# A change to a kernel

A Trainium2 kernel in raw Bass. Each change is traced through the code before it is run; then its result is given, and at the end why.

## The inputs

From the reference program:

~~~python
kernel_name = 'mk_cond_resid_d2_seqx_r4_969e3c'
~~~

The reference program's inputs, by name, type and shape:

~~~text
x: float32 [2, 1024, 256]
fside_Bx8_0: float32 [2, 8]
condB_sharedgateprob: float32 [2]
itok_B_0_2: int32 [2]
L0_cond_Wg: float32 [8, 256, 1024]
L0_cond_Wu: float32 [8, 256, 1024]
L0_cond_Wd: float32 [8, 1024, 256]
L0_cond_Sg: float32 [256, 1024]
L0_cond_Su: float32 [256, 1024]
L0_cond_Sd: float32 [1024, 256]
L1_cond_W1: float32 [256, 64]
L1_cond_b1: float32 [64]
L1_cond_v: float32 [64]
~~~

## The kernel

This version passes the check below. Parts that the changes do not touch are left out, as marked.

~~~python
from contextlib import ExitStack
from math import prod
import concourse.bass as bass
from concourse import mybir
F32 = mybir.dt.float32
F32R = mybir.dt.float32r
I32 = mybir.dt.int32
ALU = mybir.AluOpType
ACT = mybir.ActivationFunctionType
AX_X = mybir.AxisListType.X
P = 128
BANK = 512
# ... lines 13 to 16 left out
def cond_resid_kernel(nc, x, fside, shared_gate, prompt_type, Wg, Wu, Wd, Sg, Su, Sd, W1, b1, v, out):
    B, S, D = x.shape
# ... lines 19 to 21 left out
    NT = S // BANK
# ... lines 23 to 25 left out
    PAIR = 2
    LAG = 2
    HB = LAG + 1
    WR = 3
# ... lines 30 to 41 left out
    NU = len(uses)
# ... lines 43 to 49 left out
    round_at = {n - WR: n for n in range(WR, NU)}
    x_dram = x.rearrange("b (h j p) d -> b h p j d", p=P, j=PIECE)
    out_dram = out.rearrange("b (h j p) d -> b h p j d", p=P, j=PIECE)
    with ExitStack() as ctx:
# ... lines 54 to 95 left out
        for t in range(NT):
# ... lines 97 to 124 left out
        assert NT * A == P
        W1_sb = sb("W1_sb", [P, KD, 3 * A])
        b1_sb = sb("b1_sb", [P, 1])
        v_sb = sb("v_sb", [P, NT])
# ... lines 129 to 132 left out
        before = sb("before", [P, P])
        after = sb("after", [P, P])
# ... lines 135 to 192 left out
        acc_of = [banks(f"acc_of{t}", KD) for t in range(NT)]
        acc = [[acc_of[t][:, d, :] for t in range(NT)] for d in range(KD)]
# ... lines 195 to 208 left out
        gate_step = sem("gate_step")
# ... lines 210 to 245 left out
        h_done = [sem(f"h_done{t}") for t in range(NT)]
        h_hi_done = [sem(f"h_hi_done{t}") for t in range(NT)]
        h_split = [sem(f"h_split{t}") for t in range(NT)]
        down_done = [sem(f"down_done{t}") for t in range(NT)]
        acc_read = [sem(f"acc_read{t}") for t in range(NT)]
# ... lines 251 to 310 left out
        ROW = [ps[:, 0:P] for ps in (g_ps, acc[0][NT - 1])]
        BLK = [ps[:, 0:NJ] for ps in (e_ps, acc[1][NT - 1])]
        MAXB = [[e_ps, e_ps], [acc[d][NT - 1] for d in range(KD)]]
# ... lines 314 to 338 left out
        CONST_STEPS = 1 + 2 * NT + 2 + 4 + 2 + 1 + 3 + 1 + 1 + 1 + 1 + 6 + 3 + 3 + B * (2 + 4 + 6 + 3)
# ... lines 340 to 378 left out
        def _(sp):
            for i in range(0, NJ // PIECE, NT):
# ... lines 381 to 393 left out
            for t in range(NT):
# ... lines 395 to 440 left out
        def _(pool):
# ... lines 442 to 468 left out
            def split_d(n):
                if n == 0:
                    pool.wait_ge(staged_d[0], 16)
                own = slice(n * KD, (n + 1) * KD)
                hi, lo = wd[:, 0, 0, own, :], wd[:, 0, 1, own, :]
                nc.gpsimd.tensor_tensor(hi, raw_d[0][:, own, :], zero[:, 0:1].unsqueeze(2).broadcast_to([P, KD, P]),
                                        ALU.add).then_inc(d_hi_done, 1)
                pool.wait_ge(d_hi_done, n + 1)
                nc.gpsimd.tensor_tensor(lo, raw_d[0][:, own, :], hi.bitcast(F32), ALU.subtract).then_inc(d_split, 1)
# ... lines 478 to 510 left out
                pool.wait_ge(staged_g[s], 16)
                pool.wait_ge(staged_u[s], 16)
                combine(s, slice(P, PAIR * P))
            def edges():
                for m, sign in ((before, 1), (after, -1)):
                    const(nc.gpsimd.affine_select(out=m[:], in_=ones[:], compare_op=ALU.is_gt, fill=0.0, base=0,
                                                  pattern=[[sign, P]], channel_multiplier=-sign))
                const(nc.gpsimd.iota(lane_i[:], pattern=[[0, 1]], base=0, channel_multiplier=1))
                const(nc.gpsimd.iota(to_i[:], pattern=[[1, NJ]], base=0, channel_multiplier=0))
                const(nc.gpsimd.tensor_copy(lane[:], lane_i[:]))
                const(nc.gpsimd.tensor_copy(to[:], to_i[:]))
            def lanes():
                for at in LANES[1:]:
                    const(nc.gpsimd.tensor_scalar(lane[at:at + LANE, :], lane[at:at + LANE, :], -float(at), None, ALU.add))
                const(nc.gpsimd.tensor_scalar(lane_used[:], lane[:], float(NJ), None, ALU.is_lt))
                for m, compare in ((blk_before, ALU.is_gt), (blk_after, ALU.is_lt), (blk_same, ALU.is_equal)):
                    const(nc.gpsimd.tensor_scalar(m[:], to[:], lane[:, 0:1], lane_used[:, 0:1], compare, ALU.mult))
            def blanks():
                const(nc.gpsimd.affine_select(out=eye[:], in_=ones[:, 0:NJ * NJ].rearrange("p (i j) -> p i j", j=NJ),
                                              compare_op=ALU.is_equal, fill=0.0, base=0,
                                              pattern=[[1, NJ], [-1, NJ]], channel_multiplier=0))
                const(nc.gpsimd.memset(score_col[:], 0.0))
                for side in range(NT):
                    const(nc.gpsimd.memset(W1_sb[:, :, 2 * side * A:(2 * side + 1) * A], 0.0))
                    const(nc.gpsimd.memset(v_sb[(1 - side) * A:(2 - side) * A, side:side + 1], 0.0))
                const(nc.gpsimd.iota(pos_i[:], pattern=[[P, NJ]], base=0, channel_multiplier=1))
                const(nc.gpsimd.tensor_copy(pos[:], pos_i[:]))
            def flags():
                pool.wait_ge(l1_loaded, (2 + 2 * NT) * 16)
                const(nc.gpsimd.tensor_copy(ptype[:], ptype_i[:]))
                const(nc.gpsimd.tensor_scalar(is_pre[:], ptype[:], 0.0, None, ALU.is_equal))
                const(nc.gpsimd.tensor_scalar(is_post[:], ptype[:], 1.0, None, ALU.is_equal))
                const(nc.gpsimd.tensor_scalar(w_before[:], is_post[:], -1.0, 1.0, ALU.mult, ALU.add))
                const(nc.gpsimd.tensor_scalar(w_after[:], is_pre[:], -1.0, 1.0, ALU.mult, ALU.add))
                const(nc.gpsimd.tensor_tensor(w_self[:], is_pre[:], is_post[:], ALU.add))
            def biases():
                for flag, w in ((f_before, w_before), (f_after, w_after), (f_self, w_self)):
                    const(nc.gpsimd.tensor_scalar(flag[:], w[:], 1.0, -NEG_INF, ALU.subtract, ALU.mult))
                const(nc.gpsimd.tensor_tensor(cnt_slope[:], w_before[:], w_after[:], ALU.subtract))
                const(nc.gpsimd.tensor_scalar(cnt_rest[:], w_after[:], float(S - 1), None, ALU.mult))
                const(nc.gpsimd.tensor_tensor(cnt_rest[:], cnt_rest[:], w_self[:], ALU.add))
            def mask_of(b):
                one = slice(b, b + 1)
                const(nc.gpsimd.tensor_scalar(cnt[:, b, :], pos[:], cnt_slope[:, one], cnt_rest[:, one],
                                              ALU.mult, ALU.add))
                const(nc.gpsimd.tensor_scalar(mask[:, b, :], ident[:], w_self[:, one], None, ALU.mult))
                for m, w in ((before, w_before), (after, w_after)):
                    const(nc.gpsimd.tensor_scalar(mask_part[:], m[:], w[:, one], None, ALU.mult))
                    const(nc.gpsimd.tensor_tensor(mask[:, b, :], mask[:, b, :], mask_part[:], ALU.add))
            def block_masks(b):
                one = slice(b, b + 1)
                for m, one_way, other_way in ((blk_mask, blk_before, blk_after), (blk_mask_to, blk_after, blk_before)):
                    const(nc.gpsimd.tensor_scalar(m[:, b, :], one_way[:], w_before[:, one], None, ALU.mult))
                    const(nc.gpsimd.tensor_scalar(blk_part[:], other_way[:], w_after[:, one], None, ALU.mult))
                    const(nc.gpsimd.tensor_tensor(m[:, b, :], m[:, b, :], blk_part[:], ALU.add))
            def mask_ends(b):
                for m in (mask[:, b, :], blk_mask[:, b, :], blk_mask_to[:, b, :]):
                    const(nc.gpsimd.tensor_scalar(m, m, 1.0, -NEG_INF, ALU.subtract, ALU.mult))
            def make_gates():
                pool.wait_ge(gates_loaded, 2 * 16)
                nc.gpsimd.tensor_scalar(sg_rest[:], sg[:], -1.0, 1.0, ALU.mult, ALU.add).then_inc(gate_step, 1)
                nc.gpsimd.tensor_copy(gates[:, :, E:NEXP], sg[:].unsqueeze(2)).then_inc(gate_step, 1)
                pool.wait_ge(gate_step, 2)
                nc.gpsimd.tensor_tensor(gates[:, :, 0:E], probs[:], sg_rest[:].unsqueeze(2).broadcast_to([P, B, E]),
                                        ALU.mult).then_inc(gate_step, 1)
            combine_pair(0)
            for n in range(NU):
                if n % PAIR == 0 and n + PAIR < NU:
# ... lines 579 to 591 stand in the diff
                        rest_d(k)
                    if k >= 1:
                        rest_td(k - 1)
                elif k >= 0:
                    sums_d(k)
            last = NU // PAIR - 1
            rest_d(last)
            rest_td(last - 1)
            sums_d(last)
            rest_td(last)
            def rest_carry(b, n):
                half, rows = slice(n * BANK, (n + 1) * BANK), slice(LANES[2], LANES[2] + LANE)
                pool.wait_ge(carry_rounded, b * NT + n + 1)
                nc.gpsimd.tensor_tensor(carry_r[b][rows, half], carry[b][rows, half],
                                        carry_r[b][rows, half].bitcast(F32), ALU.subtract).then_inc(carry_done, 1)
            def sums_h(p):
                i = NU + p * PAIR
                pool.wait_ge(h_done[1], i + 1)
                pool.wait_ge(h_done[0], i + 1)
                if p:
                    pool.wait_ge(c_split["s2"], p)
                    pool.wait_ge(sum_made["s4"], p)
                nc.gpsimd.tensor_tensor(s3[:], a_own[:], a21[p % 2][:], ALU.subtract).then_inc(sum_made["s3"], 1)
                pool.wait_ge(sum_made["s3"], p + 1)
                pool.wait_ge(h_done[1], i + 2)
                nc.gpsimd.tensor_tensor(a21[p % 2][:], a21[p % 2][:], a_own[:], ALU.add).then_inc(sum_made["s1"], 1)
                pool.wait_ge(c_split["s3"], p + 1)
                nc.gpsimd.tensor_tensor(s3[:], a_own[:], s3[:], ALU.subtract).then_inc(sum_made["s2"], 1)
                pool.wait_ge(sum_made["s2"], p + 1)
                pool.wait_ge(h_done[0], i + 2)
                pool.wait_ge(c_split["a12"], p + 1)
                nc.gpsimd.tensor_tensor(a12[:], a12[:], s3[:], ALU.subtract).then_inc(sum_made["s4"], 1)
            def join():
                joins = [0]
                def joined_to(d, t, src):
                    dst = xT[:, 1, d, t * BANK:(t + 1) * BANK]
                    joins[0] += 1
                    nc.gpsimd.tensor_tensor(dst, dst, src, ALU.add).then_inc(joined, 1)
                    pool.wait_ge(joined, joins[0])
                pool.wait_ge(emptied, LAST_TURN - FIRST_TURN)
                joined_to(1, 0, xT[:, 1, 1, BANK:2 * BANK])
                pool.wait_ge(res_step, 1)
                joined_to(1, 0, res[:])
                pool.wait_ge(res_step, 2)
                joined_to(1, 1, p7_sb[:])
            for b in range(B):
                pool.wait_ge(p_done[3], end_of_b[b] + 1)
                nc.gpsimd.memset(x1[b][:, :, D:XA], 1.0).then_inc(x1_ones, 1)
                nc.gpsimd.memset(e_diag[b][:].bitcast(F32), 0.0).then_inc(diag_zeroed, 1)
                if b == 0:
                    for p in range(SPS):
                        sums_h(p)
                        if p in range(1, 12):
                            pool.wait_ge(sum_made["s4"], p + 1)
                        if p == 1:
                            edges()
                        elif p == 2:
                            lanes()
                        elif p == 3:
                            blanks()
                        elif p == 4:
                            flags()
                        elif p == 5:
                            biases()
                        elif p in (6, 9):
                            mask_of(p // 8)
                        elif p in (7, 10):
                            block_masks(p // 8)
# ... lines 660 to 671 left out
            for b in range(B):
                for n in range(NT):
                    if b * NT + n:
                        pool.wait_ge(carry_done, b * NT + n)
                    rest_carry(b, n)
        @block.scalar
        def _(act):
# ... lines 679 to 683 left out
            def copy_xT(b, *blocks):
                for t, k in blocks:
                    act.wait_ge(xT_done, (b * NT + t) * KD + k + 1)
                    nc.scalar.activation(xT[:, b, k, t * BANK:(t + 1) * BANK], acc[k][t][:],
                                         ACT.Copy).then_inc(xT_copied, 1)
            def round_x(b, q):
# ... lines 690 to 693 left out
                else:
                    act.wait_ge(x_turned, BLOCK[q][1] * NT + BLOCK[q][0] + 1)
                nc.scalar.activation(xs_hi[b][:, XQ[q], :], x_source(b, q), ACT.Copy).then_inc(xs_hi_done[b], 1)
            def round_w(n):
                act.wait_ge(t_step, 3 * (n // PAIR + 2 if n >= PAIR else n + 1))
                if n >= WR:
                    act.wait_ge(p_done[3], n - WR + 1)
                    act.wait_ge(wq_stored[n % WR], n // WR * 16)
                s, j = n // PAIR % RAWS, n % PAIR
                part = slice(2 if n == 1 else 0, NP)
                nc.scalar.activation(weights(n)[0][:, part, :], raw[:, s, 1 + part.start:8, j * P:(j + 1) * P],
                                     ACT.Copy).then_inc(gu_hi_done, 1)
# ... lines 706 to 716 left out
            def seed(i):
                act.wait_ge(p_done[1], i + 1)
                if i >= NU + 2:
                    act.wait_ge(h_done[0], i - 1)
# ... lines 721 to 725 left out
            def gate_first(i):
                act.wait_ge(p_done[2], i + 1)
                if i >= 2:
                    act.wait_ge(h_done[0], i - 1)
                nc.scalar.activation(silu0[:, i % 2, :], g_ps[:], ACT.Silu).then_inc(silu0_done, 1)
            def keep_p7(i):
                act.wait_ge(p_done[7], i + 1)
                if i:
                    act.wait_ge(up1_done, i)
                nc.scalar.activation(p7_sb[:], e_ps[:], ACT.Copy).then_inc(p7_copied, 1)
            def keep_v(i):
                act.wait_ge(p_done[6], i + 1)
                if i:
                    act.wait_ge(gate1_done, i)
                nc.scalar.activation(v_part[:], v_ps[i % 2][:], ACT.Copy).then_inc(v_copied, 1)
            def gate_second(i):
                act.wait_ge(gate1_done, i + 1)
                if i:
                    act.wait_ge(h_done[1], i)
                nc.scalar.activation(silu1[:], gate1[:], ACT.Silu).then_inc(silu1_done, 1)
            def round_h(t, i):
                act.wait_ge(h_done[t], i + 1)
                if i >= HB:
                    act.wait_ge(down_done[t], i - HB + 1)
                nc.scalar.activation(h_hi[t][:, i % HB, :], h_of(t, i), ACT.Copy).then_inc(h_hi_done[t], 1)
            def round_c(q, p):
# ... lines 752 to 762 left out
                if q == "a11":
                    act.wait_ge(h_done[0], i + 1)
                    src = a_own
                elif q == "a12":
                    act.wait_ge(h_done[0], i + 2)
                    src = a12
                elif q == "a22":
                    act.wait_ge(h_done[1], i + 2)
                    src = a_own
                elif p == SPS:
                    act.wait_ge(h_done[1], i + 1)
# ... lines 774 to 799 left out
                                         X1[b][n][:].rearrange("p (j d) -> p j d", d=D),
                                         ACT.Copy).then_inc(x1_copied, 1)
            def exp_blocks(b):
                act.wait_ge(dve_l1, DVE_L1["earg", b])
                nc.scalar.activation(e_blk[:, b, :], e_blk[:, b, :], ACT.Exp).then_inc(e_done, 1)
            def copy_sum(b):
                act.wait_ge(sum_done, b + 1)
                nc.scalar.activation(blk_sum[:, b, :], SUM[b], ACT.Copy).then_inc(sum_rounded, 1)
            def exp_carry(b, blocks):
                act.wait_ge(dve_l1, DVE_L1["bias", b])
                for j in blocks:
                    n, at = j * P // BANK, slice(j * P % BANK, j * P % BANK + P)
                    src = carry[b][:, j * P:(j + 1) * P]
                    if b == 0:
                        act.wait_ge(max_copied, n + 1)
                    else:
                        act.wait_ge(max_done, b * NT + n + 1)
                        src = MAXB[b][n][:, at]
                    nc.scalar.activation(carry[b][:, j * P:(j + 1) * P], src, ACT.Exp,
                                         bias=carry_bias[:, b, j:j + 1]).then_inc(carry_exp, 1)
            def round_carry(b, n):
                half = slice(n * BANK, (n + 1) * BANK)
                act.wait_ge(carry_exp, b * NJ + (n + 1) * BANK // P)
                act.wait_ge(max_done, (b + 1) * NT)
                nc.scalar.activation(carry_r[b][:, half], carry[b][:, half], ACT.Copy).then_inc(carry_rounded, 1)
            def exp_probs(b, blocks):
                act.wait_ge(col_ready, b + 1)
                for j in blocks:
                    act.wait_ge(dve_l1, DVE_L1[f"parg{j * P // BANK}", b])
                    nc.scalar.activation(probT[b][:, j, :], probT[b][:, j, :], ACT.Exp,
                                         bias=score_col[:, b, j:j + 1]).then_inc(prob_done, 1)
            def first_bank(k):
                if k == 0:
                    tanh(0)
                elif k == 1:
                    copy_col(0)
                elif k == 2:
                    copy_x1(0, 0)
                elif k == 4:
                    copy_x1(0, 3)
                elif k in (6, 7):
                    copy_max(k - 6)
            def second_bank(k):
                if k == 1:
                    copy_row(0)
                elif k in (2, 3):
                    copy_x1(0, k - 1)
            round_x(0, 1)
            round_x(0, 2)
            act.wait_ge(xs_split[0], 1)
            copy_xT(0, BLOCK[1])
            copy_xT(0, BLOCK[4])
            act.wait_ge(xs_split[0], 2)
            copy_xT(0, BLOCK[2])
            seed(0)
            round_x(0, 4)
            round_x(0, 7)
            act.wait_ge(staged_g[0], 16)
            nc.scalar.activation(weights(1)[0][:, 0:2, :], raw[:, 0, 1:3, P:PAIR * P], ACT.Copy).then_inc(gu1_hi_done, 1)
            gate_first(0)
            round_x(0, 6)
            act.wait_ge(s_done[0], SQ[6] + 1)
            round_x(0, 5)
            keep_p7(0)
            round_x(0, 3)
            keep_v(0)
            round_w(1)
# ... lines 867 to 882 stand in the diff
                    round_x(1, q)
                if i % PAIR:
                    round_td(i // PAIR)
                elif i:
                    round_d(i // PAIR)
            def even(i, p):
                if p:
                    round_c("s1", p - 1)
                    round_c("s2", p - 1)
                seed(i + 1)
                gate_second(i)
                first_bank(L1_STEP.get(i))
                if p:
                    round_c("s4", p - 1)
                gate_first(i + 1)
                if p == SPS:
                    round_c("s3", p)
                keep_p7(i + 1)
                round_c("a11", p)
                keep_v(i + 1)
                second_bank(L1_STEP.get(i))
            def odd(i, p):
                if p < SPS:
                    round_c("s3", p)
                if i + 1 < NG:
                    seed(i + 1)
                if p == SPS:
                    act.wait_ge(c_used["a11"], SPS)
                    nc.scalar.activation(res[:], P_BANK["a11"], ACT.Copy).then_inc(p1_kept, 1)
                gate_second(i)
                if i + 1 < NG:
                    gate_first(i + 1)
                round_c("a22", p)
                if i + 1 < NG:
                    keep_p7(i + 1)
                round_c("a12", p)
                if i + 1 < NG:
                    keep_v(i + 1)
            for p in range(SPS + 1):
                even(NU + p * PAIR, p)
                odd(NU + p * PAIR + 1, p)
            exp_blocks(0)
            exp_carry(0, range(NJ))
            for n in range(NT):
                round_carry(0, n)
            exp_probs(0, range(NJ))
            tanh(1)
            copy_x1(1, 0)
            copy_col(1)
            copy_row(1)
            copy_x1(1, 1)
            copy_sum(0)
            copy_x1(1, 2, 3)
            exp_blocks(1)
            halves = [range(n * BANK // P, (n + 1) * BANK // P) for n in range(NT)]
            for blocks in halves:
                exp_carry(1, blocks)
            round_carry(1, 0)
            exp_probs(1, halves[0])
            round_carry(1, 1)
            exp_probs(1, halves[1][:HEAD])
            copy_sum(1)
            exp_probs(1, halves[1][HEAD:])
        @block.vector
        def _(dve):
            nc.vector.memset(blank[:].bitcast(F32), 0.0).then_inc(blank_ready, 1)
            def half_of(b, t, k):
                return xT[:, b, k, t * BANK:(t + 1) * BANK]
            def combine_x(b, q):
                a11, a12, a21, a22 = (half_of(b, t, k) for t in range(NT) for k in range(KD))
                if b:
                    dve.wait_ge(xs_split[0], NP)
                    dve.wait_ge(x_turned, KD * NT)
                dst = sum_of(b, q)
                if q == 5:
                    ins = nc.vector.scalar_tensor_tensor(out=dst, in0=a21 if b else acc[0][1][:], scalar=-1.0, in1=a22,
                                                         op0=ALU.mult, op1=ALU.subtract)
                elif q == 7:
                    ins = nc.vector.tensor_tensor(dst, a11, a21 if b else acc[0][1][:], ALU.subtract)
                elif q == 6:
                    dve.wait_ge(s_done[b], SQ[5] + 1)
                    ins = nc.vector.scalar_tensor_tensor(out=dst, in0=sum_of(b, 5), scalar=-1.0, in1=a11,
                                                         op0=ALU.mult, op1=ALU.subtract)
                else:
                    dve.wait_ge(s_done[b], SQ[6] + 1)
                    ins = nc.vector.tensor_tensor(dst, a12, sum_of(b, 6), ALU.subtract)
                ins.then_inc(s_done[b], 1)
            def turn_x(k, t):
                half = slice(t * BANK, (t + 1) * BANK)
                dve.wait_ge(x_cut_loaded[k], P // CUT * 16)
                nc.vector.transpose(xT[:, 1, k, half], x_cut[:, k, half]).then_inc(x_turned, 1)
            def rest_x(b, q):
                dve.wait_ge(xs_hi_done[b], ROUNDED[b].index(q) + 1)
                if b == 0 and q == 4:
                    dve.wait_ge(xT_copied, COPIED.index(q) + 1)
                nc.vector.tensor_tensor(xs_lo[b][:, XQ[q], :], x_source(b, q),
                                        xs_hi[b][:, XQ[q], :].bitcast(F32), ALU.subtract).then_inc(xs_split[b], 1)
            def rest_w(n):
                dve.wait_ge(gu_hi_done, n + 1)
                if n == PAIR + 1:
                    dve.wait_ge(gu_split, n)
                hi, lo = weights(n)
                s, j = n // PAIR % RAWS, n % PAIR
                part = slice(2 if n == 1 else 0, NP)
                nc.vector.tensor_tensor(lo[:, part, :], raw[:, s, 1 + part.start:8, j * P:(j + 1) * P],
                                        hi[:, part, :].bitcast(F32), ALU.subtract).then_inc(gu_split, 1)
            rest_x(0, 1)
            rest_x(0, 2)
            dve.wait_ge(xT_done, KD + 1)
            nc.vector.tensor_copy(half_of(0, 1, 0), acc[0][1][:]).then_inc(xT_own, 1)
            dve.wait_ge(xT_copied, COPIED.index(4) + 1)
            combine_x(0, 5)
            dve.wait_ge(xT_own, 1)
            combine_x(0, 7)
            combine_x(0, 6)
            rest_x(0, 7)
            dve.wait_ge(xs_hi_done[0], ROUNDED[0].index(6) + 1)
            dve.wait_ge(xT_copied, COPIED.index(2) + 1)
            combine_x(0, 3)
            for q in (6, 4):
                rest_x(0, q)
            dve.wait_ge(gu1_hi_done, 1)
            nc.vector.tensor_tensor(weights(1)[1][:, 0:2, :], raw[:, 0, 1:3, P:PAIR * P],
                                    weights(1)[0][:, 0:2, :].bitcast(F32), ALU.subtract).then_inc(gu1_split, 1)
            rest_x(0, 5)
            COMBINE_X1 = {X1_AT + 2 * k: (q,) for k, q in enumerate(SQ)}
            TURN_X1 = {X1_AT - 8 + 2 * k * NT + 2 * t: (k, t) for k in range(KD) for t in range(NT)}
            REST_X1 = {X1_AT + 9 + 2 * k: (q,) for k, q in enumerate(ROUNDED[1])}
            def gate_of(i):
                b, n = groups[i][:2]
                e = uses[n][0]
                return gates[:, b, e:e + 1]
            def second_gate(i):
                dve.wait_ge(p_done[4], i + 1)
                dve.wait_ge(v_copied, i + 1)
                if i:
                    dve.wait_ge(silu1_done, i)
                nc.vector.tensor_tensor(gate1[:], e_ps[:], v_part[:], ALU.add).then_inc(gate1_done, 1)
            def second_up(i):
                dve.wait_ge(p_done[5], i + 1)
                dve.wait_ge(p7_copied, i + 1)
                nc.vector.tensor_tensor(up1[:], v_ps[i % 2][:], p7_sb[:], ALU.add).then_inc(up1_done, 1)
            def hidden_second(i):
                dve.wait_ge(silu1_done, i + 1)
                dve.wait_ge(up1_done, i + 1)
                if i >= NU:
                    r, p = i - NU, (i - NU) // PAIR
                    if i == NU:
                        dve.wait_ge(gu_split, NU)
                        dve.wait_ge(d_split, NU)
                        dve.wait_ge(td_split, NU // PAIR)
                    if r % PAIR == 0:
                        dst = a21[p % 2]
                        if p >= 2:
                            dve.wait_ge(c_split["s1"], p - 1)
                    else:
                        dst = a_own
                        dve.wait_ge(c_split["a11"], p + 1)
                        if p < SPS:
                            dve.wait_ge(sum_made["s3"], p + 1)
                else:
                    dst = h1
                    if i:
                        dve.wait_ge(h_split[1], i)
                    else:
                        dve.wait_ge(gate_step, 3)
                nc.vector.scalar_tensor_tensor(out=dst[:], in0=silu1[:], scalar=gate_of(i), in1=up1[:],
                                               op0=ALU.mult, op1=ALU.mult).then_inc(h_done[1], 1)
            def hidden_first(i):
                dve.wait_ge(silu0_done, i + 1)
                dve.wait_ge(p_done[3], i + 1)
                if i < NU:
                    dst = v_ps[i % 2][:]
                else:
                    r, p = i - NU, (i - NU) // PAIR
                    if r % PAIR == 0:
                        dst = a_own[:]
                        if p:
                            dve.wait_ge(c_split["a22"], p)
                            dve.wait_ge(sum_made["s2"], p)
                    else:
                        dst = a12[:]
                        if p:
                            dve.wait_ge(c_split["s4"], p)
                nc.vector.scalar_tensor_tensor(out=dst, in0=silu0[:, i % 2, :], scalar=gate_of(i),
                                               in1=v_ps[i % 2][:], op0=ALU.mult, op1=ALU.mult).then_inc(h_done[0], 1)
            def rest_c(q, p):
                src = {"a11": a_own, "a22": a_own, "a12": a12, "s1": a21[p % 2], "s2": s3,
                       "s3": a21[p % 2] if p == SPS else s3, "s4": a12}[q]
                hi, lo = home(q, p)
                dve.wait_ge(c_hi_done[q], p + 1)
                nc.vector.tensor_tensor(lo, src[:], hi.bitcast(F32), ALU.subtract).then_inc(c_split[q], 1)
            def empty(i):
                if i < FIRST_TURN or i > LAST_TURN:
                    return
                q, pairs = turn_of(i)
                dst = into(q, 1)
                dve.wait_ge(c_used[q], pairs[-1] + 1)
                if q == "s4":
                    dve.wait_ge(x_less, 1)
                nc.vector.tensor_tensor(dst, TURN, dst, ALU.add).then_inc(emptied, 1)
            def rest_h(t, i):
                dve.wait_ge(h_hi_done[t], i + 1)
                nc.vector.tensor_tensor(h_lo[t][:, i % HB, :], h_of(t, i), h_hi[t][:, i % HB, :].bitcast(F32),
                                        ALU.subtract).then_inc(h_split[t], 1)
            def add_acc(t, i):
                b = groups[i][0]
                half = slice(t * BANK, (t + 1) * BANK)
                dve.wait_ge(down_done[t], NU + (PAIR if b else 0))
                if b:
                    dve.wait_ge(joined, 3)
                    dve.wait_ge(res_step, 4)
                    dve.wait_ge(emptied, LAST_TURN - FIRST_TURN + 1)
                for d in range(KD):
                    nc.vector.tensor_tensor(xT[:, b, d, half], LAST[t][d] if b else acc[d][t][:], xT[:, b, d, half],
                                            ALU.add).then_inc(acc_read[t], 1)
            counted = [0]
            def step_done(name, b, ins):
                counted[0] += 1
                assert DVE_L1[name, b] == counted[0], (name, b)
                ins.then_inc(dve_l1, 1)
            def after_step(name, b):
                dve.wait_ge(dve_l1, DVE_L1[name, b])
            def block_maxima(b):
                nc.vector.memset(row_before[b][:, 0:1], NEG_INF).then_inc(row_edges, 1)
                nc.vector.memset(row_after[b][:, P - 1:P], NEG_INF).then_inc(row_edges, 1)
                dve.wait_ge(row_copied, 2 * (b + 1))
                step_done("blkmax", b, nc.vector.tensor_reduce(blk_max[:, b:b + 1], row[b][:], AX_X, ALU.max))
                after_step("blkmax", b)
                step_done("diag", b, nc.vector.tensor_scalar(blk_max_diag[:, b, :], ident[0:NJ, 0:NJ],
                                                             blk_max[0:NJ, b:b + 1], None, ALU.mult))
            def maxima_beside(b):
                step_done("before", b, nc.vector.tensor_tensor_scan(
                    row_before[b][:, 1:P], row[b][:, 0:P - 1], row[b][:, 0:P - 1], NEG_INF, ALU.max, ALU.max))
                step_done("after", b, nc.vector.tensor_tensor_scan(
                    row_after[b][:, P - 2::-1], row[b][:, P - 1:0:-1], row[b][:, P - 1:0:-1], NEG_INF,
                    ALU.max, ALU.max))
            def max_joins(b):
                step_done("bias", b, nc.vector.tensor_scalar(carry_bias[:, b, :], blk_mask[:, b, :],
                                                             blk_max[:, b:b + 1], None, ALU.add))
# ... lines 1123 to 1148 left out
                step_done("negl", b, nc.vector.tensor_tensor(neg_r[b][rest, :], neg[b][rest, :],
                                                             neg_r[b][rest, :].bitcast(F32), ALU.subtract))
            def spread_out(b, n):
                after_step("negl", b)
                k, rows = BANK // P, 2 * LANE
                step_done(f"neg{n}", b, nc.vector.tensor_tensor(
                    neg_max[b][:, n * k:(n + 1) * k, :],
                    neg_r[b][:].bitcast(F32).unsqueeze(1).broadcast_to([rows, k, P]),
                    blk_same[0:rows, n * k:(n + 1) * k].unsqueeze(2).broadcast_to([rows, k, P]), ALU.mult))
            def prob_args(b, n):
                dve.wait_ge(max_done, b * NT + n + 1)
                if b == 0:
                    dve.wait_ge(max_copied, n + 1)
                else:
                    dve.wait_ge(carry_exp, b * NJ + (n + 1) * BANK // P)
                k = BANK // P
                step_done(f"parg{n}", b, nc.vector.tensor_tensor(
                    probT[b][:, n * k:(n + 1) * k, :], MAXB[b][n][:].rearrange("p (j q) -> p j q", q=P),
                    mask[:, b, :].unsqueeze(1).broadcast_to([P, k, P]), ALU.add))
            def block_weights(b):
                dve.wait_ge(e_done, b + 1)
                dve.wait_ge(diag_zeroed, b + 1)
                n = len(LANES) - 1
                e_all = e_blk[:, b, :].unsqueeze(2).broadcast_to([P, NJ, NJ])
                step_done("ediag", b, nc.vector.tensor_tensor(
                    e_diag[b][:, :, 0:n * LANE].rearrange("p i (n j) -> p i n j", j=LANE)[:, :, :, 0:NJ],
                    e_all.unsqueeze(2).broadcast_to([P, NJ, n, NJ]), eye[:].unsqueeze(2).broadcast_to([P, NJ, n, NJ]),
                    ALU.mult))
            def rest_sum(b):
                rows = slice(LANES[1], LANES[1] + LANE)
                dve.wait_ge(sum_rounded, b + 1)
                nc.vector.tensor_tensor(blk_sum[rows, b, :], SUM[b][rows, :], blk_sum[rows, b, :].bitcast(F32),
                                        ALU.subtract).then_inc(sum_copied, 1)
            def finish(b, blocks):
                for j in blocks[::HEAD]:
                    n, two = b * NJ + j, slice(j, j + HEAD)
                    pair = POOLED_PAIR[n // HEAD % len(POOLED_PAIR)]
                    dve.wait_ge(pool_done, n + HEAD)
                    step_done(f"den{j}", b, nc.vector.tensor_tensor(den[:, b, two], pair[:, :, D], cnt[:, b, two],
                                                                    ALU.mult))
                    after_step(f"den{j}", b)
                    step_done(f"rden{j}", b, nc.vector.reciprocal(rden[:, b, two], den[:, b, two]))
                    after_step(f"rden{j}", b)
                    for i in range(HEAD):
                        nc.vector.scalar_tensor_tensor(out=x2[:, b, j + i, :], in0=pair[:, i, 0:D],
                                                       scalar=rden[:, b, j + i:j + i + 1], in1=x1[b][:, j + i, 0:D],
                                                       op0=ALU.mult, op1=ALU.add).then_inc(out_done, 1)
            def second_layer(k):
                if k == 1:
                    dve.wait_ge(const_step, CONST_STEPS)
                    block_maxima(0)
                elif k == 2:
                    maxima_beside(0)
                elif k == 3:
                    max_joins(0)
                elif k == 4:
                    negative_maxima(0)
                elif k in (5, 6):
                    spread_out(0, k - 5)
            def second_layer_bank(k):
                if k == 3:
                    carried_maxima(0)
                elif k in (6, 7):
                    prob_args(0, k - 6)
            for i in range(NU):
                second_gate(i)
                if i == 0:
                    rest_x(0, 3)
# ... lines 1217 to 1228 stand in the diff
                    turn_x(*TURN_X1[i])
                for q in COMBINE_X1.get(i, ()):
                    combine_x(1, q)
                for q in REST_X1.get(i, ()):
                    rest_x(1, q)
            def even(i, p):
                second_gate(i)
                if i == ADD_AT:
                    add_acc(1, end_of_b[0])
                empty(i - 1)
                second_up(i)
                hidden_second(i)
                second_layer_bank(L1_STEP.get(i))
                if p == 0:
                    c12, c22 = into("s4", 1), into("s1", 1)
                    nc.vector.tensor_tensor(c12, c12, c22, ALU.subtract).then_inc(x_less, 1)
                else:
                    rest_c("s1", p - 1)
                    rest_c("s2", p - 1)
                hidden_first(i)
                if p:
                    rest_c("s4", p - 1)
                if p == SPS:
                    rest_c("s3", p)
                rest_c("a11", p)
                second_layer(L1_STEP.get(i))
            def odd(i, p):
                second_gate(i)
                empty(i - 1)
                second_up(i)
                hidden_second(i)
                if p == 0:
                    add_acc(0, end_of_b[0])
                rest_c("s3", p)
                hidden_first(i)
                rest_c("a22", p)
                rest_c("a12", p)
            def last_odd(i, p):
                second_gate(i)
                second_up(i)
                hidden_second(i)
                empty(i - 1)
                dve.wait_ge(p1_kept, 1)
                dve.wait_ge(c_used["s2"], SPS)
                nc.vector.tensor_tensor(res[:], P_BANK["s2"], res[:], ALU.add).then_inc(res_step, 1)
                hidden_first(i)
                dve.wait_ge(c_used["s3"], SPS)
                dve.wait_ge(res_step, 1)
                nc.vector.tensor_tensor(p7_sb[:], P_BANK["s3"], res[:], ALU.add).then_inc(res_step, 1)
                rest_c("a22", p)
                rest_c("a12", p)
                c11, c21 = xT[:, 1, 0, 0:BANK], xT[:, 1, 0, BANK:2 * BANK]
                dve.wait_ge(c_used["a11"], SPS)
                nc.vector.tensor_tensor(c11, P_BANK["a11"], c11, ALU.add).then_inc(res_step, 1)
                dve.wait_ge(res_step, 2)
                nc.vector.tensor_tensor(c21, c21, p7_sb[:], ALU.add).then_inc(res_step, 1)
                dve.wait_ge(joined, 2)
                empty(LAST_TURN)
            for p in range(SPS):
                even(NU + p * PAIR, p)
                odd(NU + p * PAIR + 1, p)
            even(NG - PAIR, SPS)
            last_odd(NG - 1, SPS)
            add_acc(0, NG - 1)
            add_acc(1, NG - 1)
            block_weights(0)
            block_maxima(1)
            maxima_beside(1)
# ... lines 1297 to 1302 left out
            for n in range(NT):
# ... lines 1304 to 1309 left out
        def _(pe):
            def transpose_x(t):
                n = NJ // NT
# ... lines 1313 to 1399 left out
            def last_down(f, t):
                k, q = SP0 + SPS, (("a11", "s3"), ("a12", "a22"))[f][t]
                if f == 0 and t == 0:
                    pe.wait_ge(wd_fetched[k % DR], (SPS // DR + 1) * 16)
                    pe.wait_ge(silu0_done, NG)
                    pe.wait_ge(h_done[0], NG - 1)
# ... lines 1406 to 1416 left out
            def attn(b):
                for t in range(NT):
                    pe.wait_ge(acc_read[t], KD * (b + 1))
                    for k in range(KD):
                        mm = nc.tensor.matmul(ATT[b][:], W1_sb[:, k, (1 - t) * A:(1 - t) * A + P],
                                              xT[:, b, k, t * BANK:(t + 1) * BANK], start=t == 0 and k == 0,
                                              stop=t == NT - 1 and k == KD - 1, skip_group_check=True)
                mm.then_inc(attn_done, 1)
            def score_cols(b):
                pe.wait_ge(tanh_done, b + 1)
                n = NJ // NT
# ... lines 1428 to 1487 left out
            def pool_carries(b, blocks):
                pe.wait_ge(sum_copied, b + 1)
                for j in blocks:
                    n = b * NJ + j
                    pe.wait_ge(carry_done, b * NT + j * P // BANK + 1)
# ... lines 1493 to 1610 left out
~~~

## The check

Each version is built for the chip and then run in the instruction-level simulator with its race detector on. The run must end, and the outputs must be finite and agree with the reference within bounds. A version can fail by a data race, a semaphore race, a deadlock, NaN or inf, wrong values, a read of memory that it has not written, or a refusal by the build. The simulator fills memory that was never written with NaN and refuses most reads of bytes that still belong to an earlier tile.

## Change 1, to the kernel above

~~~diff
--- before.py
+++ after.py
@@ -579,13 +579,13 @@
                     combine_pair(n // PAIR + 1)
                 if n == 0:
                     make_gates()
-                if n < PAIR:
-                    split_d(n)
                 if n == 0:
                     hi, lo = weights(PAIR)
                     pool.wait_ge(gu_hi_done, PAIR + 1)
                     pool.wait_ge(gu_split, PAIR)
                     nc.gpsimd.tensor_tensor(lo[:], raw[:, 1, 1:8, 0:P], hi[:].bitcast(F32), ALU.subtract).then_inc(gu_split, 1)
+                if n < PAIR:
+                    split_d(n)
                 k = n // PAIR - 1
                 if n % PAIR == 0:
                     if k >= 1:
@@ -867,16 +867,22 @@
             ROUND_X1 = {X1_AT + 8 + 2 * k: (q,) for k, q in enumerate(ROUNDED[1])}
             for i in range(NU):
                 seed(i + 1)
+                if i == 1:
+                    round_w(3)
                 gate_second(i)
                 if i == 0:
                     round_w(2)
                 gate_first(i + 1)
-                if i == 1:
-                    round_w(3)
-                round_h(1, i)
-                keep_p7(i + 1)
-                round_h(0, i)
-                keep_v(i + 1)
+                if i < PAIR:
+                    keep_p7(i + 1)
+                    round_h(0, i)
+                    keep_v(i + 1)
+                    round_h(1, i)
+                else:
+                    round_h(1, i)
+                    keep_p7(i + 1)
+                    round_h(0, i)
+                    keep_v(i + 1)
                 if i in round_at and i:
                     round_w(round_at[i])
                 for q in ROUND_X1.get(i, ()):
@@ -1217,12 +1223,19 @@
                 second_up(i)
                 if i == 0:
                     rest_w(1)
+                elif i <= PAIR:
+                    rest_h(1, i - 1)
+                    if i == 1:
+                        rest_w(3)
+                if i < PAIR:
+                    hidden_first(i)
+                    hidden_second(i)
+                    rest_h(0, i)
+                    continue
                 hidden_second(i)
-                if i >= NT and i - 1 in round_at:
+                if i - 1 in round_at:
                     rest_w(round_at[i - 1])
                 hidden_first(i)
-                if i == 1:
-                    rest_w(3)
                 rest_h(1, i)
                 rest_h(0, i)
                 if i in TURN_X1:
~~~

### Trace

1. The diff, hunk by hunk.
 - Pool: in the trip n == 0, the `lo` subtraction for `weights(PAIR)` (reads raw slot 1, waits `gu_hi_done` >= 3 and `gu_split` >= 2, increments `gu_split`) moves ahead of `split_d(0)` (`d_hi_done`, `d_split`).
 - Scalar: `round_w(3)` in trip 1 moves ahead of `gate_second(1)`; in trips 0 and 1 the order becomes keep_p7, round_h(0), keep_v, round_h(1).
 - Vector: trips 0 and 1 run hidden_first, hidden_second, rest_h(0), then `continue`; rest_h(1, i-1) moves to trips 1 and 2 after second_up; rest_w(3) moves ahead of the hidden steps; `i >= NT` is dropped.

2. Pool, n == 0. After `make_gates()` the queue waits for `gu_hi_done` >= 3. Its increments come from round_w(1), round_w(2), round_w(3) and, by rest_w's wait `gu_hi_done, n + 1` with n = 1 needing 2, one earlier increment for n = 0 from lines not printed. So 3 means round_w(2) done. Scalar issues round_w(2) in trip 0 after seed(1) and gate_second(0). gate_second(0) waits gate1_done >= 1, from second_gate(0), which needs p_done[4] and v_copied. None of these waits on split_d. `gu_split` >= 2 needs rest_w(1), issued by Vector in trip 0 after second_up(0), before any hidden step. Does Vector need `d_split` there? No: `d_split` is awaited by Vector only at i == NU. Closed for these two engines.

3. Does PE need `d_split` before round_w(2) or rest_w(1) can finish? round_w(2) waits `t_step` >= 3*(2//2+2) = 9, from combine(s) on Pool; `combine_pair(1)` is issued at the head of n == 0, before. PE's first down product needs h parts from rest_h, later than trip 0's up/gate products p_done[4..7] of i = 0. seed(1) needs p_done[1] >= 2, that is PE's use 1; it stands before gate_second(0) in both versions. Down for use 0 lags by LAG = 2, so its wait on d_split stands after products of use 1 or 2. Closed as far as printed.

4. make_gates' three steps precede the moved block, so `gate_step` >= 3 does not depend on it. Formerly hidden_second(0) held that wait; now hidden_first(0) comes first. hidden_first reads `gate_of(i)` = gates[:, b, e]. Its own waits are silu0_done >= 1, p_done[3] >= 1. Who orders the read of gates?
 - Before: hidden_second(0) waited `gate_step` >= 3 on the Vector queue, and hidden_first(0) came after it in the same queue, so that wait covered it.
 - After: in trip 0, second_gate(0), rest_x(0, 3), second_up(0), rest_w(1), hidden_first(0). The `gate_step` wait is inside hidden_second(0), issued after hidden_first(0).

5. Does another wait give the order? What precedes hidden_first(0) on Vector: rest_w(1) waits `gu_hi_done` >= 2 (Scalar's round_w(1), whose wait is `t_step` >= 3*(1+1) = 6). Could t_step 6 imply make_gates? t_step comes from Pool's combine. round_w(1) has n < PAIR, so it waits 3*(n+1) = 6 and not the later pair. combine_pair(0) is issued before the loop and combine_pair(1) at its head, both before make_gates. Pool increments before make_gates cannot imply its completion.

6. The other waits: silu0_done >= 1 from gate_first(0), whose p_done[2] >= 1 is PE. p_done[3] >= 1 is PE's product. p7_copied >= 1 and v_copied >= 1 are Scalar. gate1_done is Vector's own. Does any of these depend on Pool after make_gates? `gates_loaded` is a DMA pair waited on only by Pool in the printed lines. Rest_x, combine_x wait for xs_hi_done, s_done, xT_copied. PE's first use needs weights(0), and weights(1) for use 1; these depend on gu_split for the early parts, which Pool or Vector sets; those parts precede gates. The `gu_split` that Pool adds after make_gates is the third one, for weights(2). So none reaches `gate_step`. The wait in rest_w(3), `gu_split` >= 3, which does follow make_gates on Pool, comes only in trip 1, after hidden_first(0).

7. The missing order is therefore: Pool writes gates[:, :, E:NEXP] and gates[:, :, 0:E] (three instructions, the last with `gate_step` 3), Vector reads gates[:, 0, e] as its scalar in hidden_first(0) with no wait between. Could lines 1217 to 1222 hold a `gate_step` wait? The diff's context starts at `second_up(i)`, and the printed loop head runs `second_gate(i)`, `if i == 0: rest_x(0, 3)`. The numbers say 1217 to 1228 stand in the diff's old text, and its hunk begins at 1217, so nothing of that loop is hidden. `second_gate`, `second_up`, `rest_w` and `hidden_first` are printed whole, without `gate_step`. Pool's wait is for DMA plus combine_pair(1), which itself waits for weight DMAs, so the writes can come late as well. On the simulator either a race report or unwritten bytes follows.

8. Remaining places. Scalar trip 0: round_h(0, 0) waits h_done[0] >= 1, given by hidden_first(0), which needs p_done[3] and silu0 only; round_h(1, 0) waits h_done[1]. gate_second(1) waits `h_done[1]` >= 1, already met. keep_v(1) after round_h(0, 0) needs v_ps[1]. Vector trip 1: hidden_second(1) waits h_split[1] >= 1, set by rest_h(1, 0) in trip 1 just before. Trip 2 sets it to 2 from rest_h(1, 1) before hidden_second(2), which waits 2. Closed.

9. round_w(3) ahead of gate_second(1): waits t_step >= 9, p_done[3] >= 1, wq_stored[0] >= 16*1. `wq_stored` comes from storing weights(0), by DMA not printed in full. rest_w(3) in trip 1 waits gu_hi_done >= 4 and `gu_split` >= 3, from Pool's moved block; met. Removing `i >= NT`: trips 0, 1 continue, so i >= 2 = NT only; i = 2 tests 1 in round_at and does rest_w(4), as before.

10. Which finding is met first? The deadlock questions close on the printed lines. The read of `gates` in hidden_first(0) has no order with make_gates on any schedule. The detector reports an unordered pair whichever comes first in time; if the read came ahead of the write it would meet unwritten bytes, but the first use needs many matmuls, while make_gates needs two small DMAs and combine_pair(1), so the write probably lands earlier. The forecast is a data race on `gates` between Pool's write and Vector's scalar read.

Verdict before the run: it fails with a data race (chance of passing: 6 in 100).

### Result

The version failed with a data race.

~~~text
RaceCondition: Single-core race (core 0)
READ(gates_109) without proper synchronization with prior op WRITE(gates_109) which is Pool instruction #24, but this READ is only synchronized with Pool instructions through #18.
Prior Instruction I-884 :  PL TensorTensor wait:S[gate_step]>=2 out=[dt.float32@gates_109_set:[[18, 128], [9, 2], [1, 8]]] in=[dt.float32@probs_106_set:[[16, 128], [1, 16]], dt.float32@sg_rest_108_set:[[2, 128], [1, 2], [0, 8]]] op=AluOpType.mult  update:S[gate_step]++1
Current Instruction I-6209 : DVE TensorScalarPtr wait:S[p3_done]>=1 out=[dt.float32@v_both_set:[[1024, 128], [1, 512]]] in=[dt.float32@silu0_62_set:[[1024, 128], [1, 512]], dt.float32@gates_109_set:[[18, 128], [1, 1]], dt.float32@v_both_set:[[1024, 128], [1, 512]]] op0=AluOpType.mult reverse0=False op1=AluOpType.mult reverse1=False apply_transpose=False is_tensor_scalar_addr=False is_scalar_tensor_tensor=True is_tensor_tensor_scan=False negate_second_output=False  update:S[h_done0]++1
~~~

## Trying a fix

Step 4 finds this fault. I-884 is the last `tensor_tensor` of `make_gates`, Pool #24, which raises `gate_step` to 3; I-6209 is `hidden_first(0)`, which waits only for `silu0_done` and `p_done[3]` and is synchronized through Pool #18. It needs `gate_step` >= 3 before that read.

~~~diff
--- before.py
+++ after.py
@@ -1059,4 +1059,6 @@
                 dve.wait_ge(p_done[3], i + 1)
                 if i < NU:
+                    if i == 0:
+                        dve.wait_ge(gate_step, 3)
                     dst = v_ps[i % 2][:]
                 else:
~~~

The wait now stands on the Vector queue before the first read of `gates`, and covers the later reads too. Pool issues `make_gates` before its wait for `gu_hi_done`, and `rest_w(1)` precedes `hidden_first(0)`, so no cycle appears. No count changes. The remaining risk is a second fault from the new order, likely in left-out PE lines that rely on `h_split[1]` or `h_hi_done[1]` coming first. Chance of passing: 84 in 100.

The patched version failed with a data race.

~~~text
RaceCondition: Single-core race (core 0)
WRITE(up1_67) without proper synchronization with prior op READ(up1_67) which is DVE instruction #19, but this WRITE is only synchronized with DVE instructions through #18.
Prior Instruction I-6214 : DVE TensorScalarPtr wait:S[gate_step]>=3 out=[dt.float32@h1_74_set:[[512, 128], [1, 512]]] in=[dt.float32@silu1_63_set:[[512, 128], [1, 512]], dt.float32@gates_109_set:[[18, 128], [1, 1]], dt.float32@up1_67_set:[[512, 128], [1, 512]]] op0=AluOpType.mult reverse0=False op1=AluOpType.mult reverse1=False apply_transpose=False is_tensor_scalar_addr=False is_scalar_tensor_tensor=True is_tensor_tensor_scan=False negate_second_output=False  update:S[h_done1]++1
[cut]
~~~

### A second try, on top of the first

The first fault is gone: the run reaches `up1`, and another race that it hid now shows. The prior op I-6214, DVE #19, is `hidden_second(0)`, which reads `up1` and raises `h_done1`; the cut message omits the writer, which by the code is `second_up(1)`, synchronized through #18. Before the change, `rest_h(1, 0)` stood between them and its `h_hi_done[1]` wait, fed by `round_h(1, 0)`, implied `h_done[1]` >= 1. The change puts `rest_h(1, i - 1)` after `second_up(i)`. What remains ahead is `rest_h(0, 0)`, which follows only `h_done[0]`, and `p_done[4]`, `p_done[5]`, `silu1_done`, `v_copied` and `p7_copied`, none of which needs `hidden_second(0)`. `second_up(2)` has the same gap. A wait for `h_done[1]` >= i in `second_up` mends both and keeps the new order.

~~~diff
--- before.py
+++ after.py
@@ -1028,4 +1028,6 @@
                 dve.wait_ge(p_done[5], i + 1)
                 dve.wait_ge(p7_copied, i + 1)
+                if i:
+                    dve.wait_ge(h_done[1], i)
                 nc.vector.tensor_tensor(up1[:], v_ps[i % 2][:], p7_sb[:], ALU.add).then_inc(up1_done, 1)
             def hidden_second(i):
~~~

`hidden_second(i - 1)` precedes `second_up(i)` on the Vector queue and raises `h_done[1]` to i, so the wait can be met and orders the read of `up1` before the write. The next increment stands after the wait, so the count is safe. The reuse of `h1` keeps its `h_split[1]` wait. What remains uncertain is the left-out PE code, where down products may lean on the old order of the splits. Chance of passing: 82 in 100.

The patched version passed the check.

The run confirms the two waits together, though not on a chip. They cure both races and keep the new order. For i > PAIR, below NU, the second wait is redundant: `rest_h(1, i - 1)` still stands ahead. The `gate_step` wait left in `hidden_second(0)` is redundant too. The passing run bears out neither forecast's worry about left-out PE lines. The wait for i == 2 was not tested alone, and no other place shows a need.

## Why change 1 failed

A read by one engine needs a wait that covers the other engine's write. Before the change, the wait in `hidden_second(0)` served `hidden_first(0)` as well.

The run with the first wait alone showed a second rule: queue order alone does not satisfy the check when a Vector instruction overwrites what an earlier one reads. It does not show whether a chip would spoil `up1` without the second wait.

The Trainium skill's architecture page says that engines synchronise only through semaphores and that unsynced access to the same memory is a real hazard. Whether stale gates would be read depends on timing.

The trace in hindsight. The forecast was right. Step 4 decided it by placing the `gate_step` wait inside `hidden_second(0)`, now issued later; steps 5 to 7 look for other cover and find none, which the first run bears out.

Step 7 is false in "(three instructions, the last with `gate_step` 3)" as a count of writes to `gates`: two instructions write it, and the first of the three writes `sg_rest`.

Step 3's order on PE and the source of `t_step` in step 5 rest on left-out lines. Step 10's "the write probably lands earlier" was a guess, and the message agrees with it: it names the WRITE as the prior op and the READ as the current one.

Step 8 never tests the reuse of `up1` by second_up(1) and second_up(2), and its "Closed" stops short of that. The run with the first wait alone raced on the read of `up1` by `hidden_second(0)`, and so at `second_up(1)` by the code; the patched version, with the `h_done[1]` wait added, passed. The gap at `second_up(2)` is read from the code alone.

To carry over. When two instructions on one engine swap places, list the waits that the former first one carried for the other, and check that each buffer the new first one reads, here `gates` from Pool, still has a wait ahead of it. Do the same for each buffer that a later instruction on the same queue overwrites, here `up1`, when a step such as `rest_h(1, i - 1)` moves behind the overwrite.
